# A change to a kernel

A Trainium2 kernel in raw Bass. Each change is traced through the code before it is run; then its result is given, and at the end why.

## The inputs

From the reference program:

~~~python
kernel_name = 'mk_flamingo_gated_d1_seqx_r4_9f9e9b'
~~~

The reference program's inputs, by name, type and shape:

~~~text
x: float32 [4, 1024, 256]
ctx_1024: float32 [4, 154, 256]
g_xattn: float32 [1]
g_ffn: float32 [1]
L0_xattn_Wq: float32 [256, 256]
L0_xattn_bq: float32 [256]
L0_xattn_Wk: float32 [256, 256]
L0_xattn_bk: float32 [256]
L0_xattn_Wv: float32 [256, 256]
L0_xattn_bv: float32 [256]
L0_xattn_Wo: float32 [256, 256]
L0_xattn_bo: float32 [256]
L0_ffn_W1: float32 [256, 1024]
L0_ffn_b1: float32 [1024]
L0_ffn_A1: float32 [3, 256, 8]
L0_ffn_B1: float32 [3, 8, 1024]
L0_ffn_R1: float32 [256, 3]
L0_ffn_W2: float32 [1024, 256]
L0_ffn_b2: float32 [256]
L0_ffn_A2: float32 [3, 1024, 8]
L0_ffn_B2: float32 [3, 8, 256]
L0_ffn_R2: float32 [1024, 3]
~~~

## The kernel

This version passes the check below. Parts that the changes do not touch are left out, as marked.

~~~python
from contextlib import ExitStack
import numpy as np
import concourse.bass as bass
from concourse import mybir
F32 = mybir.dt.float32
F32R = mybir.dt.float32r
ACT = mybir.ActivationFunctionType
ALU = mybir.AluOpType
AX = mybir.AxisListType
B, T, E, S, H = 4, 1024, 256, 154, 16
D = E // H
HID, NE, R = 1024, 3, 8
P = 128
CH = 512
UB = T // CH
TT = CH // P
FT = E // P
HT = HID // P
NG = H // 2
NQ = H // 4
SR = S - P
ZC = 28
NL = NE * R
W2N = E + ZC
HR = 64
KM = 6
LR = 96
# ... lines 28 to 31 left out
        self.sem, self.per = sem, per
    def at(self, n, k=None):
        return self.per * n + (self.per if k is None else k)
def build(nc, x, ctx_in, wq, wkv, wo, w1, w2, a1, lora, tables, turns, out):
    with ExitStack() as stack:
        def sb(name, shape, dt=F32):
            return stack.enter_context(nc.sbuf_tensor(name, shape, dt))
        def count(name, per):
            return Count(stack.enter_context(nc.semaphore(name)), per)
        x_ln = sb("x_ln", [P, TT, E])
        x1 = sb("x1", [P, 2, TT, E])
        xn = sb("xn", [P, TT, E])
        xT_hi = sb("xT_hi", [P, FT, CH], F32R)
        xT_lo = sb("xT_lo", [P, FT, CH], F32R)
# ... lines 46 to 50 left out
        qT = sb("qT", [P, NG, CH], F32R)
        max_t = sb("max_t", [P, TT, 2, H // 2], F32R)
        max_f = split[0:H // 2, NQ * 512:].rearrange("p (f t) -> p f t", f=2)
        probs = sb("probs", [P, 8, CH])
        probs_r = sb("probs_r", [P, NQ, CH])
        q_c, q_s = probs[:, 0:2, :], probs[:, 2:4, :]
        qh = probs[:, 4:6, :].bitcast(F32R)
        ql = q_c.bitcast(F32R)
# ... lines 59 to 61 left out
        wq_hi, wq_lo = (sb(f"wq_{n}", [P, FT, E], F32R) for n in ("hi", "lo"))
        wkv_sb = sb("wkv_sb", [P, FT, 2 * E])
        wo_hi, wo_lo = (sb(f"wo_{n}", [P, 2, E], F32R) for n in ("hi", "lo"))
        a1_sb = sb("a1_sb", [P, FT, 32])
        w1_hi, w1_lo = (sb(f"w1_{n}", [P, FT, HID], F32R) for n in ("hi", "lo"))
        w2_hi, w2_lo = (sb(f"w2_{n}", [P, HT, W2N], F32R) for n in ("hi", "lo"))
        lora_sb = sb("lora_sb", [LR, HID + E], F32R)
        km = sb("km", [P, NG, 2, S], F32R)
        kr = sb("kr", [P, NG * (P + 32)], F32R)
        v_sb = sb("v_sb", [P, H, 32])
        vr_sb = sb("vr_sb", [P, 4, 32])
# ... lines 73 to 78 stand in the diff
        turn = sb("turn", [P, UB, 2, CH])
        ident_r = sb("ident_r", [P, P], F32R)
# ... lines 81 to 86 left out
        half = sb("half", [P, TT])
        eps = sb("eps", [P, TT])
        pace = sb("pace", [P, 1])
        gate = sb("gate", [P, 2])
# ... lines 91 to 106 left out
        bv_b, bo_b = cols(E), cols(E)
        g_b, bk_c, bq_c = cols(2), cols(2), cols(2)
        psX = stack.enter_context(nc.psum_tensor("psX", [P, 4, CH], F32))
        psF = stack.enter_context(nc.psum_tensor("psF", [P, 3, CH], F32))
        psO = stack.enter_context(nc.psum_tensor("psO", [P, CH], F32))
# ... lines 112 to 133 left out
        tab_loaded = count("tab_loaded", 16)
# ... lines 135 to 138 left out
        w_lo = {n: count(f"{n}_lo", 1) for n in w_loaded}
        const_p = count("const_p", 1)
        const_v = count("const_v", 1)
        gate_ready = count("gate_ready", 1)
        gbo_ready = count("gbo_ready", 1)
        ln1_stat, ln1_agg = count("ln1_stat", TT), count("ln1_agg", TT)
        ln1_eps, ln1_rstd, ln1_out = count("ln1_eps", 1), count("ln1_rstd", 2), count("ln1_out", TT)
# ... lines 146 to 149 left out
        xT_ps, xT_lo_s = count("xT_ps", FT), count("xT_lo_s", FT)
        xT_hi_a, xT_hi_v = count("xT_hi_a", 1), count("xT_hi_v", 1)
        x2T_ps, x2T_hi_s, x2T_lo_s = count("x2T_ps", FT), count("x2T_hi_s", FT), count("x2T_lo_s", FT)
# ... lines 153 to 158 stand in the diff
        maxT_s, max_rows = ([count(f"{n}{f}", per) for f in range(2)] for n, per in (("maxT_s", 1), ("max_rows", 16)))
        sc_ps, sc_exp = count("sc_ps", 10), count("sc_exp", 10)
        pv_ps, pv_t = count("pv_ps", NQ), count("pv_t", NQ)
# ... lines 162 to 173 left out
        k_high_s, k_low_s = count("k_high_s", 1), count("k_low_s", 1)
        k_rows, kr_rows = count("k_rows", 192), count("kr_rows", 192)
# ... lines 176 to 178 left out
        out_d = out.rearrange("b (u p k) e -> b u p k e", u=UB, k=TT)
        q6, q7 = probs[:, 6, :], probs[:, 7, :]
# ... lines 181 to 188 stand in the diff
                  {"w1": (w1_hi, w1_lo), "wo": (wo_hi, wo_lo), "w2": (w2_hi, w2_lo),
                   "wq": (wq_hi, wq_lo)}.items()}
        halves["w2a"], halves["w2b"] = ([t[:, 0:n_w2] for t in halves["w2"]], [t[:, n_w2:] for t in halves["w2"]])
        halves["lora1"], halves["lora2"] = ([t, t[64:LR, :]] for t in (lora_sb[:, 0:HID], lora_sb[:, HID:HID + E]))
        def low_args(n):
            hi, lo = halves[n]
# ... lines 195 to 202 stand in the diff
            return (k_lo if t == 2 else k_hi)[HR * hh:HR * hh + HR, s, :].bitcast(F32)
        def km_dst(t, s, hh):
            return km[HR * hh + 2 * t + s:HR * hh + HR:8, :, hh, :].bitcast(F32)
        def rest_blocks(rows):
            return kr[rows, :].rearrange("p (g z) -> p g z", z=P + 32)[:, :, 0:SR]
        def kr_dst(t, s, hh):
            return rest_blocks(slice(HR * hh + 2 * t + s, HR * hh + HR, 8)).bitcast(F32)
        block = stack.enter_context(nc.Block())
        @block.sync
        def _(sp):
            sp.dma_start(x_ln[:, :, :], x_d[0, 0]).then_inc(x_loaded.sem, 16)
# ... lines 214 to 227 stand in the diff
                    sp.dma_start(q_dst(0, s), probs[:, 4 + s, :]).then_inc(q_rows.sem, 16)
                sp.dma_start(qT[KM::HR, :, :].bitcast(F32), zero[:, :].bitcast(F32)).then_inc(q_rows.sem, 16)
                for s in range(2):
                    sp.wait_ge(q_lo.sem, q_lo.at(c, s + 1))
                    sp.dma_start(q_dst(1, s), probs[:, s, :]).then_inc(q_rows.sem, 16)
            def rows_of_keys(b):
                if b:
# ... lines 235 to 241 stand in the diff
            def rows_of_rest_keys(b):
                if b == 0:
                    sp.wait_ge(kr_init.sem, 2)
                for t, s, hh in key_parts(range(3)):
                    sp.dma_start(kr_dst(t, s, hh), key_src(t, s, hh)[:, P:S]).then_inc(kr_rows.sem, 16)
            def rows_of_maxima(c):
                for f in range(2):
                    sp.wait_ge(maxT_s[f].sem, maxT_s[f].at(c))
                    sp.dma_start(qT[KM::HR, 4 * f:4 * f + 4, :].bitcast(F32),
# ... lines 251 to 260 stand in the diff
            rows_of_maxima(0)
            for c in range(1, B * UB):
                if c % 2 == 0:
                    rows_of_keys(c // 2)
                rows_of_queries(c)
# ... lines 266 to 269 left out
        def _(pool):
# ... lines 271 to 274 left out
            nc.gpsimd.memset(half[:, :], -0.5).then_inc(const_p.sem, 1)
# ... lines 276 to 283 left out
            def rstd(which, agg, eps_s, out_s, c):
# ... lines 285 to 292 left out
                nc.gpsimd.tensor_tensor(ln_b[:, which, :], ln_n[:, which, :], ln_r[:, which, :],
                                        ALU.mult).then_inc(out_s.sem, 1)
            def residual_base(b, u):
                pool.wait_ge(x1_loaded[u].sem, x1_loaded[u].at(b))
                for k in range(TT):
                    ins = nc.gpsimd.tensor_tensor(x1[:, u, k], x1[:, u, k], bo_b, ALU.add)
                ins.then_inc(xb_ready.sem, 1)
            def stage_low(n):
                pool.wait_ge(w_hi[n].sem, 1)
                nc.gpsimd.tensor_tensor(**low_args(n)).then_inc(w_lo[n].sem, 1)
            def step(b, u, first=False, last=False):
                c = 2 * b + u
                if not first:
                    rstd(1, ln2_agg, ln2_eps, ln2_rstd, c - 1)
# ... lines 307 to 323 stand in the diff
                step(b, 0)
                step(b, 1)
# ... lines 326 to 329 left out
        def _(act):
            def copy(out_ap, in_ap, **kw):
                return nc.scalar.activation(out_ap, in_ap, ACT.Copy, **kw)
            def stage_high(n):
                act.wait_ge(w_loaded[n].sem, 16)
                copy(halves[n][0], staged[n]).then_inc(w_hi[n].sem, 1)
            def heads_high(c, f2):
                act.wait_ge(o_back.sem, o_back.at(c, f2 + 1))
                copy(oT_hi[:, f2, :], o_t[:, f2, 1, :]).then_inc(o_hi.sem, 1)
# ... lines 339 to 341 left out
            def load(b, u, c):
                act.wait_ge(ln1_out.sem, ln1_out.at(c - 1))
                act.dma_start(x_ln[:, :, :], x_d[b, u]).then_inc(x_loaded.sem, 16)
            def reload(b, u, c, full):
# ... lines 346 to 353 stand in the diff
                act.dma_start(ctx_sb[:, 0, :], ctx_in[b, 0:P]).then_inc(ctx_loaded.sem, 16)
                act.dma_start(ctx_sb[0:SR, 1, :], ctx_in[b, P:S]).then_inc(ctx_loaded.sem, 16)
            def xT_high(c):
                act.wait_ge(xT_ps.sem, xT_ps.at(c, 1))
                copy(xT_hi[:, 0, :], psF[:, 1, :]).then_inc(xT_hi_a.sem, 1)
            def x2T_high(d, bank=2):
                for f in range(FT):
                    act.wait_ge(x2T_ps.sem, x2T_ps.at(d, f + 1))
                    copy(xT_hi[:, f, :], psX[:, bank + f, :]).then_inc(x2T_hi_s.sem, 1)
            def ctx_copy(b):
                act.wait_ge(ctxT_ps.sem, ctxT_ps.at(b))
                copy(ctxT[:, :, :], psF[:, 0, 0:2 * S].rearrange("p (f s) -> p f s", f=FT)).then_inc(ctxT_s.sem, 1)
# ... lines 366 to 372 left out
            def key_constants():
                act.wait_ge(const_p.sem, 2)
                one = [ident_0[:, HR * hh + KM:HR * hh + KM + 1].unsqueeze(2) for hh in range(2)]
                for hh in range(2):
                    copy(km[:, :, hh, :], one[hh].to_broadcast([P, NG, S])).then_inc(km_init.sem, 1)
                act.wait_ge(kr_zero.sem, 1)
                for hh in range(2):
                    rows = slice(HR * hh, HR * hh + HR)
                    copy(rest_blocks(rows), one[hh][rows].to_broadcast([HR, NG, SR])).then_inc(kr_init.sem, 1)
            def key_high(b):
                act.wait_ge(k_rot.sem, k_rot.at(b))
                copy(k_hi[:, :, :], k_c[:, :, :]).then_inc(k_high_s.sem, 1)
            def rows_of_keys(b):
                if b:
                    act.wait_ge(sc_ps.sem, sc_ps.at(2 * b - 1))
                act.wait_ge(km_init.sem, 2)
# ... lines 389 to 404 stand in the diff
                nc.scalar.activation(h_hi[:, m, :], hidden_bank(d, m), ACT.Relu).then_inc(w1_hi_s.sem, 1)
            def maxima_copy(c):
                act.wait_ge(maxT_ps.sem, maxT_ps.at(c, 1))
                copy(max_f[:, 0, :], psO[0:H // 2, :], scale=-1.0).then_inc(maxT_s[0].sem, 1)
# ... lines 409 to 412 left out
            def gate2_copy(e, pr):
                act.wait_ge(z2T_ps.sem, z2T_ps.at(e, pr + 1))
                copy(zT[:, 256 * pr:256 * pr + 256], psO[0:LR, 0:256]).then_inc(z2T_s.sem, 1)
# ... lines 416 to 418 left out
            def gate1_copy(d):
                act.wait_ge(z1T_ps.sem, z1T_ps.at(d))
                copy(zT[:, :], psO[0:LR, :]).then_inc(z1T_s.sem, 1)
            def step(b, u, first=False, second=False, last=False):
                c = 2 * b + u
                d, e = c - 1, c - 2
                full = not first and not second
                if full and not last:
# ... lines 427 to 433 stand in the diff
                    gate2_exp(e, 0)
                if full:
                    gate2_copy(e, 0)
                if not first:
                    normalise(1, x1[:, 1 - u], d, ln2_rstd, ln2_out_a, (xT_ps, c), range(2))
# ... lines 439 to 443 left out
                if not first:
                    gate1_exp(d)
                    gate1_copy(d)
                    for m in range(HT):
# ... lines 448 to 452 left out
                        if m == 5 and not last:
                            normalise(0, x_ln, c + 1, ln1_rstd, ln1_out, (x2T_ps, d))
# ... lines 455 to 469 stand in the diff
                        dst = probs_r[:, n:n + 2, :]
                    else:
# ... lines 472 to 477 stand in the diff
                        if u == 1:
                            ctx_copy(b + 1)
# ... lines 480 to 488 left out
                    heads_high(c, 1)
            act.dma_start(ctx_0[:, 0, :], ctx_in[0, 0:P]).then_inc(ctx_loaded.sem, 16)
# ... lines 491 to 505 stand in the diff
            for b in range(1, B - 1):
# ... lines 507 to 530 left out
        def _(dve):
# ... lines 532 to 560 left out
            def gates_weigh(v, e, n, i, K, e_done):
# ... lines 562 to 579 left out
                V.tensor_tensor(zs[:, K, 32:32 + NL], zg[:, K], zs[:, K, 0:NL].bitcast(F32),
                                ALU.subtract).then_inc(v.sem, 1)
            def residual(d, u):
                for j in range(2):
# ... lines 584 to 586 left out
                    V.scalar_tensor_tensor(out=x1[:, u, 2 * j:2 * j + 2, :],
                                           in0=psX[:, j, :].rearrange("p (k e) -> p k e", k=2),
                                           scalar=gate[:, 0:1], in1=x1[:, u, 2 * j:2 * j + 2, :],
                                           op0=ALU.mult, op1=ALU.add).then_inc(x1_s.sem, 1)
            def xT_split(c):
                dve.wait_ge(xT_ps.sem, xT_ps.at(c))
                V.tensor_copy(xT_hi[:, 1, :], psF[:, 2, :]).then_inc(xT_hi_v.sem, 1)
                for f, hi_s in ((1, xT_hi_v), (0, xT_hi_a)):
# ... lines 595 to 600 stand in the diff
                    V.tensor_tensor(xT_lo[:, f, :], psX[:, bank + f, :], xT_hi[:, f, :].bitcast(F32),
                                    ALU.subtract).then_inc(x2T_lo_s.sem, 1)
            def q_products(c, u):
                dve.wait_ge(turn_loaded.sem, turn_loaded.at(u))
                for s in range(2):
                    dve.wait_ge(q_ps.sem, q_ps.at(c, s + 1))
                    for dst, w in ((q_c, s), (q_s, 1 - s)):
                        V.scalar_tensor_tensor(out=dst[:, w, :], in0=q_bank(c, s), scalar=bq_c[:, s:s + 1],
                                               in1=turn[:, u, w ^ s, :], op0=ALU.add, op1=ALU.mult).then_inc(q_prod.sem, 1)
            def q_turn(c):
                dve.wait_ge(q_prod.sem, q_prod.at(c))
                for s, op in enumerate((ALU.subtract, ALU.add)):
                    V.tensor_tensor(q_c[:, s, :], q_c[:, s, :], q_s[:, s, :], op).then_inc(q_rot.sem, 1)
            def q_low(c, parts=range(2)):
                for s in parts:
                    dve.wait_ge(q_hi.sem, q_hi.at(c, s + 1))
                    V.tensor_tensor(ql[:, s, :], q_c[:, s, :], qh[:, s, :].bitcast(F32), ALU.subtract).then_inc(q_lo.sem, 1)
            def values_bias(b):
                dve.wait_ge(v_ps.sem, v_ps.at(b))
                V.tensor_tensor(v_sb[:, :, 0:D], psF[:, 2, 0:E].rearrange("p (h d) -> p h d", d=D),
                                bv_b.rearrange("p (h d) -> p h d", d=D), ALU.add).then_inc(v_evac.sem, 1)
                for j in range(4):
                    q = slice(32 * j, 32 * j + SR)
                    own = slice(4 * D * j, 4 * D * j + 4 * D)
                    V.tensor_tensor(vr_sb[q, :, 0:D],
                                    psF[q, 2, E:E + 4 * D].rearrange("p (j d) -> p j d", d=D),
                                    bv_b[q, own].rearrange("p (j d) -> p j d", d=D),
                                    ALU.add).then_inc(v_evac.sem, 1)
            def key_products(b):
                if b == 0:
                    dve.wait_ge(tab_loaded.sem, 16)
                dve.wait_ge(k_ps.sem, k_ps.at(b))
                for s in range(2):
                    for dst, w in ((k_c, s), (k_s, 1 - s)):
                        V.scalar_tensor_tensor(out=dst[:, w, :], in0=key_bank(b)[:, s, :], scalar=bk_c[:, s:s + 1],
                                               in1=turn_k[:, w ^ s, :], op0=ALU.add, op1=ALU.mult).then_inc(k_prod.sem, 1)
            def key_turn(b):
                dve.wait_ge(k_prod.sem, k_prod.at(b))
                for s, op in enumerate((ALU.subtract, ALU.add)):
                    V.tensor_tensor(k_c[:, s, :], k_c[:, s, :], k_s[:, s, :], op).then_inc(k_rot.sem, 1)
            def key_low(b):
                dve.wait_ge(k_high_s.sem, k_high_s.at(b))
                V.tensor_tensor(k_lo[:, :, :], k_c[:, :, :], k_hi[:, :, :].bitcast(F32), ALU.subtract).then_inc(k_low_s.sem, 1)
            def h_low(d, m):
                dve.wait_ge(w1_hi_s.sem, w1_hi_s.at(d, m + 1))
                V.scalar_tensor_tensor(out=h_lo[:, m, :], in0=hidden_bank(d, m), scalar=0.0,
# ... lines 647 to 653 stand in the diff
                                AX.X, ALU.max).then_inc(max_red.sem, 1)
            def copy_z2(d, k):
                n = (2, 3, 1, 4)[k] if d is LAST - 1 else (1, 2, 4, 3)[k] if d is LAST else k + 1
                dve.wait_ge(w2_ps.sem, w2_ps.at(d, n))
                z = psX[:, 2, 0:ZC] if d is LAST and k == 3 else out_bank(d, k)[:, E:W2N]
                V.tensor_copy(zc[:, k, 0:ZC], z).then_inc(g2_c.sem, 1)
            def gates2(d, pr):
                dve.wait_ge(g2_c.sem, g2_c.at(d, 3 if d is LAST - 1 and pr == 0 else 2 * pr + 2))
# ... lines 662 to 664 left out
            def finish(d, u, k):
                dve.wait_ge(y_ps.sem, y_ps.at(d, k + 1))
                V.scalar_tensor_tensor(out=x1[:, u, k, :], in0=out_bank(d, k)[:, 0:E], scalar=gate[:, 1:2],
                                       in1=x1[:, u, k, :], op0=ALU.mult, op1=ALU.add).then_inc(y_out.sem, 1)
# ... lines 669 to 683 left out
            def head_low(c, f2):
                dve.wait_ge(o_hi.sem, o_hi.at(c, f2 + 1))
                V.tensor_tensor(oT_lo[:, f2, :], o_t[:, f2, 1, :], oT_hi[:, f2, :].bitcast(F32),
                                ALU.subtract).then_inc(o_lo.sem, 1)
# ... lines 688 to 693 left out
            def gates1_weigh(d):
                gates_weigh(g1_v, g1_e, d, 1, slice(0, TT), g1_e.at(d))
# ... lines 696 to 699 left out
            def step(b, u, first=False, second=False, last=False):
                c = 2 * b + u
# ... lines 702 to 710 stand in the diff
                    head_blocks(d, 2)
                    head_blocks(d, 3)
                    head_norm(d, 1)
                    head_back(d, 1)
                    if second:
                        head_low(d, 1)
                        q_products(c, u)
                        q_turn(c)
                    else:
# ... lines 720 to 726 stand in the diff
                if full:
                    copy_z2(e, 0)
# ... lines 729 to 752 left out
                    gates2(e, 1)
                if first:
# ... lines 755 to 760 stand in the diff
                    if full:
                        finish(e, u, 2)
# ... lines 763 to 767 left out
                    for m in range(HT):
                        if m < HT - 1:
                            reduce_max(c, 2 * m + 3)
                        if m == HT - 2:
                            h_low(d, m - 1)
                            maxima_copy(c)
                        if m != HT - 3:
                            h_low(d, m)
                        if m < HT - 2:
                            reduce_max(c, 2 * m + 4)
# ... lines 778 to 784 stand in the diff
                head_blocks(c, 0)
                head_blocks(c, 1)
                head_norm(c, 0)
                head_back(c, 0)
                if u == 1 and not last:
                    key_low(b + 1)
                head_low(c, 0)
                if not last and not first:
                    q_products(c + 1, 1 - u)
# ... lines 794 to 796 left out
            dve.wait_ge(v_zero.sem, 1)
            V.memset(v_sb[:, :, DSEL:DSEL + 1], 1.0)
# ... lines 799 to 812 stand in the diff
                step(b, 0)
                step(b, 1)
# ... lines 815 to 851 left out
        def _(pe):
            mm = nc.tensor.matmul
            ident = ident_r[:, :].bitcast(F32)
            def tokens(k):
                return slice(P * k, P * k + P)
            def transpose_x(c, banks, src_s, ps, steady=False):
                pe.wait_ge(src_s.sem, src_s.at(c))
                for f in range(FT):
                    if steady:
                        pe.wait_ge(w1_lo_s.sem, w1_lo_s.at(c - 2, HT - 1 + f))
                    for k in range(TT):
                        ins = nc.tensor.transpose(banks[:, f, tokens(k)], xn[:, k, P * f:P * f + P], ident)
                    ins.then_inc(ps.sem, 1)
            def transpose_x2(d, bank=2):
                for n, k in enumerate((0, 2, 1, 3)):
                    done = ln2_out_v if k >= 2 else ln2_out_a
                    pe.wait_ge(done.sem, done.at(d, k % 2 + 1))
                    for f in range(FT):
                        ins = nc.tensor.transpose(psX[:, bank + f, tokens(k)], xn[:, k, P * f:P * f + P], ident)
                        if n == TT - 1:
                            ins.then_inc(x2T_ps.sem, 1)
            def ctx_transposed(b, src):
                pe.wait_ge(ctx_loaded.sem, ctx_loaded.at(b))
                for f in range(FT):
                    nc.tensor.transpose(psF[:, 0, S * f:S * f + P], src[:, 0, P * f:P * f + P], ident)
# ... lines 877 to 888 stand in the diff
                        for f in range(FT):
                            ins = mm(q_bank(c, s), w[:, f, P * s:P * s + P], a[:, f, :], start=n == 0, stop=n == 5)
                            n += 1
                    ins.then_inc(q_ps.sem, 1)
            def project_out(d, c, second):
                if c is not None and not second:
                    pe.wait_ge(q_prod.sem, q_prod.at(c))
                if second:
                    pe.wait_ge(w_lo["wo"].sem, 1)
                pe.wait_ge(o_hi.sem, o_hi.at(d))
                pe.wait_ge(o_lo.sem, o_lo.at(d))
                for k in range(TT):
                    o_ps = psX[:, k // 2, E * (k % 2):E * (k % 2) + E]
                    n = 0
                    for a, w in ((oT_hi, wo_hi), (oT_lo, wo_hi), (oT_hi, wo_lo)):
                        for f in range(2):
                            ins = mm(o_ps, a[:, f, tokens(k)], w[:, f, :], start=n == 0, stop=n == 5)
# ... lines 906 to 908 left out
            def project_k(b):
                pe.wait_ge(ctxT_s.sem, ctxT_s.at(b))
                for s in range(2):
                    for f in range(FT):
                        ins = mm(key_bank(b)[:, s, :], wkv_sb[:, f, P * s:P * s + P], ctxT[:, f, :],
# ... lines 914 to 944 left out
            def lora1_operand(d):
                pe.wait_ge(g1_v.sem, g1_v.at(d))
                o_ps = psO[0:LR, :].rearrange("r (j k p) -> r k j p", j=4, k=TT)
                for k in range(TT):
                    ins = nc.tensor.transpose(o_ps[:, k].bitcast(F32R), zs[:, k, :], ident_r[:, :])
                ins.then_inc(z1T_ps.sem, 1)
            def hidden_main(d, m, second=False, first=0, end=6):
# ... lines 952 to 963 left out
                ops = [(a, w, f) for a, w in ((xT_hi, w1_hi), (xT_lo, w1_hi), (xT_hi, w1_lo)) for f in range(FT)]
                for n in range(first, end):
                    a, w, f = ops[n]
                    mm(hidden_bank(d, m), w[:, f, P * m:P * m + P], a[:, f, :], start=n == 0, stop=False)
            def hidden_lora(d, m):
                if m == 0:
# ... lines 970 to 978 stand in the diff
                if i >= 2:
                    pe.wait_ge(max_red.sem, max_red.at(c, i - 1))
                for g in range(4 * half + 2 * j, 4 * half + 2 * j + 2):
                    ins = mm(psX[:, g % 4, 0:2 * S].rearrange("p (h s) -> p h s", h=2), qT[:, g, tokens(k)],
                             km[:, g, :, 0:S], start=True, stop=True)
                ins.then_inc(max_ps.sem, 1)
            def out_tile(d, k, m0=0, m1=HT):
# ... lines 986 to 990 left out
                cs = slice(0, E if k == 3 and d is LAST else W2N)
                for m in range(m0, m1):
# ... lines 993 to 995 left out
                    for i, (a, w) in enumerate(((h_hi, w2_hi), (h_lo, w2_hi), (h_hi, w2_lo))):
                        ins = mm(out_bank(d, k)[:, cs], a[:, m, tokens(k)], w[:, m, cs],
# ... lines 998 to 1000 left out
            def last_routes():
                for m in range(HT):
                    for i, (a, w) in enumerate(((h_hi, w2_hi), (h_lo, w2_hi), (h_hi, w2_lo))):
                        ins = mm(psX[:, 2, 0:ZC], a[:, m, tokens(3)], w[:, m, E:W2N],
                                 start=m == 0 and i == 0, stop=m == HT - 1 and i == 2)
                ins.then_inc(w2_ps.sem, 1)
            def lora2_operand(d, pr):
# ... lines 1008 to 1010 left out
                for j in range(2):
                    ins = nc.tensor.transpose(psO[0:LR, tokens(j)].bitcast(F32R), zs[:, 2 * pr + j, :], ident_r[:, :])
                ins.then_inc(z2T_ps.sem, 1)
            def out_lora(d, pr):
                pe.wait_ge(z2T_s.sem, z2T_s.at(d, pr + 1))
                for k in (2 * pr, 2 * pr + 1):
# ... lines 1017 to 1023 stand in the diff
                    pe.wait_ge(z1T_s.sem, z1T_s.at(c - 1))
                for k in range(TT):
                    ins = nc.tensor.transpose(psO[0:H // 2, tokens(k)].bitcast(F32R), max_t[:, k, half, :], ident_r[:, :])
                ins.then_inc(maxT_ps.sem, 1)
            def scores(c, i):
                if i < 2:
                    pe.wait_ge(max_red.sem, max_red.at(c, 15 + i))
# ... lines 1031 to 1037 left out
                if kind == "rest":
                    for k in range(4):
                        for hh in range(2):
                            rows = slice(HR * hh, HR * hh + HR)
                            o = (P + 32) * (2 * n + k) - 32 * k
                            ins = mm(psX[:, 2 * (1 - i % 2) + hh, :], kr[rows, o:o + P], qT[rows, 2 * n + k, :],
                                     start=k == 0, stop=k == 3)
                else:
                    for hh in range(2):
                        rows = slice(HR * hh, HR * hh + HR)
# ... lines 1048 to 1053 left out
            def values_rest(c, pair, first, last):
# ... lines 1055 to 1059 left out
                for block in range(4):
                    for r in (2 * pair, 2 * pair + 1):
                        j, rows = place(r, block), slice(32 * r, 32 * r + 32)
                        mm(pv_bank(r)[32 * j:32 * j + 32, :], vr_sb[rows, j, :], probs_r[rows, block, :],
                           start=pair == 1 or block >= 2, stop=pair == 0 and block < 2)
            def values(c, part, first=False):
# ... lines 1066 to 1070 left out
                for n in (2 * part, 2 * part + 1):
                    p = MAIN_PAIRS[n]
                    for hh in range(2):
                        r = p % 4
                        j = place(r, 2 * (p // 4) + hh)
                        ins = mm(pv_bank(r)[32 * j:32 * j + 32, :], v_sb[:, 4 * r + j, :], probs[:, 2 * (n % 4) + hh, :],
                                 start=part == 0, stop=part > 0)
                ins.then_inc(pv_ps.sem, 1)
            def step(b, u, first=False, second=False, last=False):
                c = 2 * b + u
# ... lines 1081 to 1087 stand in the diff
                    pe.wait_ge(pv_t.sem, pv_t.at(d, 2))
                    out_tile(e, 0)
# ... lines 1090 to 1095 left out
                if full:
                    lora2_operand(e, 0)
                    out_tile(e, 2, 0, HT // 2)
                    out_lora(e, 0)
                    out_tile(e, 2, HT // 2, HT)
                    out_tile(e, 3, 0, HT - 2)
# ... lines 1102 to 1108 stand in the diff
                        pe.wait_ge(q_prod.sem, q_prod.at(c))
                    transpose_x2(d)
                    if full:
                        out_tile(e, 3, HT - 2, HT)
# ... lines 1113 to 1170 left out
                if last:
                    out_tile(LAST - 1, 2, 5, 8)
# ... lines 1173 to 1187 stand in the diff
                step(b, 0)
                step(b, 1)
# ... lines 1190 to 1227 left out
MAIN_PAIRS = (0, 1, 4, 5, 2, 3, 6, 7)
LAST = B * UB - 1
# ... lines 1230 to 1260 left out
    wq = i["L0_xattn_Wq"].T[:, perm_q].reshape(FT, P, E).transpose(1, 0, 2).reshape(P, -1)
    wkv = _np.concatenate([i["L0_xattn_Wk"].T[:, perm_q], i["L0_xattn_Wv"].T[:, perm_v]], 1)
    wo = i["L0_xattn_Wo"].T[perm_v].reshape(2, 2, 4, D, E).transpose(2, 1, 3, 0, 4).reshape(P, -1)
    w1 = i["L0_ffn_W1"].reshape(FT, P, HID).transpose(1, 0, 2).reshape(P, -1)
# ... lines 1265 to 1272 left out
    lo = _np.concatenate([i["L0_ffn_B1"].reshape(NL, HID), i["L0_ffn_B2"].reshape(NL, E)], 1)
# ... lines 1274 to 1280 left out
    rows = _np.concatenate([i["L0_xattn_bv"][perm_v], i["L0_xattn_bo"], i["g_xattn"], i["g_ffn"]])
# ... lines 1282 to 1292 left out
~~~

## The check

Each version is built for the chip and then run in the instruction-level simulator with its race detector on. The run must end, and the outputs must be finite and agree with the reference within bounds. A version can fail by a data race, a semaphore race, a deadlock, NaN or inf, wrong values, a read of memory that it has not written, or a refusal by the build. The simulator fills memory that was never written with NaN and refuses most reads of bytes that still belong to an earlier tile.

## Change 1, to the kernel above

~~~diff
--- before.py
+++ after.py
@@ -73,6 +73,7 @@
         k_c, k_s = sb("k_c", [P, 2, S]), sb("k_s", [P, 2, S])
         k_hi, k_lo = sb("k_hi", [P, 2, S], F32R), sb("k_lo", [P, 2, S], F32R)
         zero = sb("zero", [2 * NG, CH], F32R)
+        w2_raw = sb("w2_raw", [P, (HT - 1) * W2N])
         ctx_sb = sb("ctx_sb", [P, 2, E])
         ctxT = sb("ctxT", [P, FT, S])
         tab = sb("tab", [P, tables.shape[1]])
@@ -153,6 +154,9 @@
         q_ps, q_prod, q_rot = count("q_ps", 2), count("q_prod", 4), count("q_rot", 2)
         q_zero = count("q_zero", 1)
         q_hi, q_lo, q_rows = count("q_hi", 2), count("q_lo", 2), count("q_rows", 112)
+        fx_ps, fx_hi_a, fx_hi_v, fx_lo = (count(f"fx_{n}", per) for n, per in (("ps", FT), ("hi_a", 1), ("hi_v", 1), ("lo", FT)))
+        fq_ps, fq_prod, fq_rot = count("fq_ps", 2), count("fq_prod", 4), count("fq_rot", 2)
+        fq_hi, fq_lo, fq_rows = count("fq_hi", 2), count("fq_lo", 2), count("fq_rows", 96)
         turn_loaded = count("turn_loaded", 16)
         max_ps, max_red = count("max_ps", TT * NG // 2), count("max_red", TT * NG // 2)
         maxT_ps = count("maxT_ps", 2)
@@ -181,8 +185,8 @@
         flat_h = heads_t[:, :, :, :].rearrange("p a b c -> p (a b c)")
         x1_0, x1_1 = (x1[:, u, :, :].rearrange("p k e -> p (k e)") for u in range(UB))
         n_w2 = (HT - 1) * W2N
-        staged = {"wq": q6, "wo": x1_1[:, 0:2 * E], "w1": flat_h, "w2a": flat_h[:, 0:n_w2],
-                  "w2b": q6[:, 0:W2N], "lora1": x1_0[0:LR, :], "lora2": q7[0:LR, 256:256 + E]}
+        staged = {"wq": q6, "wo": x1_1[:, 0:2 * E], "w1": flat_h, "w2a": w2_raw[:, :],
+                  "w2b": x1_1[:, 2 * E:2 * E + W2N], "lora1": x1_0[0:LR, :], "lora2": q7[0:LR, 256:256 + E]}
         ident_0 = q7[:, 128:256]
         ctx_0 = probs_r[:, 3, :].rearrange("p (a e) -> p a e", a=2)
         halves = {n: [t[:, :, :].rearrange("p a b -> p (a b)") for t in pair] for n, pair in
@@ -195,8 +199,16 @@
             if n in ("lora1", "lora2"):
                 return dict(out=lo, in0=staged[n][64:LR, :], in1=hi[64:LR, :].bitcast(F32), op=ALU.subtract)
             return dict(out=lo, in0=staged[n], in1=hi.bitcast(F32), op=ALU.subtract)
-        def q_dst(t, s):
-            return qT[2 * t + s::8, :, :].bitcast(F32)
+        def q_dst(t, s, cs=slice(0, CH)):
+            return qT[2 * t + s::8, :, cs].bitcast(F32)
+        def part(h):
+            return slice(CH // 2 * h, CH // 2 * h + CH // 2)
+        def first_xT(h, f):
+            return psX[:, 2 + f, 0:CH // 2] if h else psF[:, 1 + f, 0:CH // 2]
+        def max_unit(c, i):
+            if c == 0:
+                return i % 8 // 4, 2 * (i // 8) + i % 4 // 2, 1 - i % 2
+            return i // 8, i % 8 // 2, 1 - i % 2
         def key_parts(terms):
             return [(t, s, hh) for t in terms for s in range(2) for hh in range(2)]
         def key_src(t, s, hh):
@@ -214,14 +226,21 @@
             def stage(n, src):
                 sp.dma_start(staged[n], src).then_inc(w_loaded[n].sem, 16)
             sp.dma_start(wkv_sb[:, :, :], wkv.rearrange("(f p) n -> p f n", p=P)).then_inc(wkv_loaded.sem, 16)
+            stage("wq", wq)
             sp.dma_start(tab[:, :], tables).then_inc(tab_loaded.sem, 16)
-            stage("wq", wq)
             sp.dma_start(turn[:, 0], turns[0]).then_inc(turn_loaded.sem, 16)
             stage("w1", w1)
             stage("wo", wo)
             sp.dma_start(a1_sb[:, :, :], a1.rearrange("p (f z) -> p f z", f=FT)).then_inc(a1_loaded.sem, 16)
             stage("lora1", lora[:, 0:HID])
             stage("lora2", lora[:, HID:HID + E])
+            def first_rows(h, hi, lo, rows):
+                for s in range(2):
+                    sp.wait_ge(hi.sem, s + 1)
+                    sp.dma_start(q_dst(0, s, part(h)), probs[:, 4 + s, part(h)]).then_inc(rows.sem, 16)
+                for s in range(2):
+                    sp.wait_ge(lo.sem, s + 1)
+                    sp.dma_start(q_dst(1, s, part(h)), probs[:, s, part(h)]).then_inc(rows.sem, 16)
             def rows_of_queries(c):
                 for s in range(2):
                     sp.wait_ge(q_hi.sem, q_hi.at(c, s + 1))
@@ -235,7 +254,7 @@
                     sp.wait_ge(sc_ps.sem, sc_ps.at(2 * b - 1))
                 else:
                     sp.wait_ge(km_init.sem, 2)
-                for t, s, hh in key_parts((0, 2)):
+                for t, s, hh in key_parts((0, 2))[0:8 if b else 6]:
                     done = k_low_s if t == 2 else k_high_s
                     sp.wait_ge(done.sem, done.at(b))
                     sp.dma_start(km_dst(t, s, hh), key_src(t, s, hh)).then_inc(k_rows.sem, 16)
@@ -251,10 +270,9 @@
                                  max_f[:, f, :].bitcast(F32)).then_inc(max_rows[f].sem, 16)
             rows_of_keys(0)
             sp.wait_ge(q_zero.sem, 1)
-            rows_of_queries(0)
-            sp.wait_ge(w_lo["w1"].sem, 1)
+            first_rows(0, fq_hi, fq_lo, fq_rows)
+            first_rows(1, q_hi, q_lo, q_rows)
             stage("w2a", w2[:, 0:n_w2])
-            sp.wait_ge(w_lo["wq"].sem, 1)
             stage("w2b", w2[:, n_w2:n_w2 + W2N])
             sp.dma_start(turn[:, 1], turns[1]).then_inc(turn_loaded.sem, 16)
             rows_of_rest_keys(0)
@@ -307,17 +325,17 @@
                 if not last:
                     rstd(0, ln1_agg, ln1_eps, ln1_rstd, c + 1)
                 if first:
-                    for n in ("wo", "lora1", "lora2"):
+                    pool.wait_ge(q_lo.sem, q_lo.at(0))
+                    for n in ("w1", "wo", "lora1", "lora2"):
                         stage_low(n)
                         pool.wait_ge(w_lo[n].sem, 1)
                     stage_low("w2a")
                     stage_low("w2b")
+                    pool.wait_ge(gbo_ready.sem, 1)
                 residual_base(b, u)
             rstd(0, ln1_agg, ln1_eps, ln1_rstd, 0)
             nc.gpsimd.memset(zero[:, :].bitcast(F32), 0.0)
             nc.gpsimd.memset(qT[:, :, :].bitcast(F32), 0.0).then_inc(q_zero.sem, 1)
-            stage_low("w1")
-            pool.wait_ge(gbo_ready.sem, 1)
             step(0, 0, first=True)
             step(0, 1)
             for b in range(1, B - 1):
@@ -346,8 +364,8 @@
                 if full:
                     act.wait_ge(stored.sem, stored.at(c - 2))
                 else:
-                    n = "wo" if u else "lora1"
-                    act.wait_ge(w_lo[n].sem, 1)
+                    for n in ("wo", "w2b") if u else ("lora1",):
+                        act.wait_ge(w_lo[n].sem, 1)
                 act.dma_start(x1[:, u], x_d[b, u]).then_inc(x1_loaded[u].sem, 16)
             def load_ctx(b):
                 act.wait_ge(ctxT_ps.sem, ctxT_ps.at(b - 1))
@@ -389,16 +407,28 @@
                 act.wait_ge(k_high_s.sem, k_high_s.at(b))
                 for t, s, hh in key_parts((1,)):
                     act.dma_start(km_dst(t, s, hh), key_src(t, s, hh)).then_inc(k_rows.sem, 16)
-            def q_high(c, first):
-                if not first:
-                    act.wait_ge(pv_ps.sem, pv_ps.at(c - 1))
+                if b == 0:
+                    act.wait_ge(k_low_s.sem, 1)
+                    for t, s, hh in key_parts((2,))[2:4]:
+                        act.dma_start(km_dst(t, s, hh), key_src(t, s, hh)).then_inc(k_rows.sem, 16)
+            def first_xT_high(h, ps, done):
+                act.wait_ge(ps.sem, 1)
+                copy(xT_hi[:, 0, part(h)], first_xT(h, 0)).then_inc(done.sem, 1)
+            def first_q_high(h, rot, done, rows):
+                for s in range(2):
+                    act.wait_ge(rot.sem, s + 1)
+                    copy(qh[:, s, part(h)], q_c[:, s, part(h)]).then_inc(done.sem, 1)
+                act.wait_ge(q_zero.sem, 1)
+                for s in range(2):
+                    act.wait_ge(done.sem, s + 1)
+                    act.dma_start(q_dst(2, s, part(h)), probs[:, 4 + s, part(h)]).then_inc(rows.sem, 16)
+            def q_high(c):
+                act.wait_ge(pv_ps.sem, pv_ps.at(c - 1))
                 for s in range(2):
                     act.wait_ge(q_rot.sem, q_rot.at(c, s + 1))
                     copy(qh[:, s, :], q_c[:, s, :]).then_inc(q_hi.sem, 1)
                 for s in range(2):
                     act.wait_ge(q_hi.sem, q_hi.at(c, s + 1))
-                    if first and s == 0:
-                        act.wait_ge(q_zero.sem, 1)
                     act.dma_start(q_dst(2, s), probs[:, 4 + s, :]).then_inc(q_rows.sem, 16)
             def relu(d, m):
                 act.wait_ge(w1_ps.sem, w1_ps.at(d, m + 1))
@@ -427,7 +457,11 @@
                     load(b + u, 1 - u, c + 1)
                 if second:
                     heads_high(d, 1)
-                q_high(c, first)
+                if first:
+                    first_q_high(0, fq_rot, fq_hi, fq_rows)
+                    first_q_high(1, q_rot, q_hi, q_rows)
+                else:
+                    q_high(c)
                 if not first and not second:
                     heads_high(d, 1)
                 if full:
@@ -455,15 +489,14 @@
                         if m == 4 and u == 1 and not last:
                             load_ctx(b + 1)
                 else:
-                    for n in ("wo", "lora1", "lora2"):
+                    for n in ("w1", "wo", "lora1", "lora2"):
                         stage_high(n)
                     normalise(0, x_ln, c + 1, ln1_rstd, ln1_out, (xT_ps, c))
+                    act.wait_ge(tab_loaded.sem, 16)
+                    nc.scalar.activation(gate[:, :], g_b, ACT.Tanh).then_inc(gate_ready.sem, 1)
                     for n in ("w2a", "w2b"):
                         stage_high(n)
                     maxima_copy(c)
-                if first:
-                    for n in ("w2b", "lora2"):
-                        act.wait_ge(w_lo[n].sem, 1)
                 for i, (kind, n) in enumerate(SCORE_STEPS):
                     act.wait_ge(sc_ps.sem, sc_ps.at(c, i + 1))
                     if kind == "rest":
@@ -472,6 +505,8 @@
                         dst = probs[:, n % 8:n % 8 + 2, :]
                         if n >= 8:
                             act.wait_ge(pv_ps.sem, pv_ps.at(c, n // 4 - 1))
+                        elif first and n == 6:
+                            act.wait_ge(w_lo["lora2"].sem, 1)
                     nc.scalar.activation(dst, psX[:, 2 * (1 - i % 2):2 * (1 - i % 2) + 2, :], ACT.Exp).then_inc(sc_exp.sem, 1)
                     if i == 2 and not last:
                         xT_high(c + 1)
@@ -491,15 +526,13 @@
             act.dma_start(ctx_0[0:SR, 1, :], ctx_in[0, P:S]).then_inc(ctx_loaded.sem, 16)
             key_constants()
             ctx_copy(0)
+            stage_high("wq")
             normalise(0, x_ln, 0, ln1_rstd, ln1_out, None)
+            first_xT_high(0, fx_ps, fx_hi_a)
             load(0, 1, 1)
-            stage_high("wq")
+            first_xT_high(1, xT_ps, xT_hi_a)
             key_high(0)
-            xT_high(0)
-            act.wait_ge(tab_loaded.sem, 16)
-            nc.scalar.activation(gate[:, :], g_b, ACT.Tanh).then_inc(gate_ready.sem, 1)
             rows_of_keys(0)
-            stage_high("w1")
             step(0, 0, first=True)
             load(1, 0, 2)
             step(0, 1, second=True)
@@ -595,6 +628,29 @@
                     dve.wait_ge(hi_s.sem, hi_s.at(c))
                     V.tensor_tensor(xT_lo[:, f, :], psF[:, 1 + f, :], xT_hi[:, f, :].bitcast(F32),
                                     ALU.subtract).then_inc(xT_lo_s.sem, 1)
+            def first_xT_split(h, ps, hi_a, hi_v, lo):
+                dve.wait_ge(ps.sem, 2)
+                V.tensor_copy(xT_hi[:, 1, part(h)], first_xT(h, 1)).then_inc(hi_v.sem, 1)
+                for f, hi_s in ((1, hi_v), (0, hi_a)):
+                    dve.wait_ge(hi_s.sem, 1)
+                    V.tensor_tensor(xT_lo[:, f, part(h)], first_xT(h, f), xT_hi[:, f, part(h)].bitcast(F32),
+                                    ALU.subtract).then_inc(lo.sem, 1)
+            def first_products(h, s, ps, prod):
+                dve.wait_ge(turn_loaded.sem, turn_loaded.at(0))
+                dve.wait_ge(ps.sem, s + 1)
+                for dst, w in ((q_c, s), (q_s, 1 - s)):
+                    V.scalar_tensor_tensor(out=dst[:, w, part(h)], in0=psX[:, 2 * h + s, 0:CH // 2],
+                                           scalar=bq_c[:, s:s + 1], in1=turn[:, 0, w ^ s, part(h)],
+                                           op0=ALU.add, op1=ALU.mult).then_inc(prod.sem, 1)
+            def first_turn(h, prod, rot):
+                dve.wait_ge(prod.sem, 4)
+                for s, op in enumerate((ALU.subtract, ALU.add)):
+                    V.tensor_tensor(q_c[:, s, part(h)], q_c[:, s, part(h)], q_s[:, s, part(h)], op).then_inc(rot.sem, 1)
+            def first_low(h, hi, lo):
+                for s in range(2):
+                    dve.wait_ge(hi.sem, s + 1)
+                    V.tensor_tensor(ql[:, s, part(h)], q_c[:, s, part(h)], qh[:, s, part(h)].bitcast(F32),
+                                    ALU.subtract).then_inc(lo.sem, 1)
             def x2T_low(d, bank=2):
                 for f in range(FT):
                     dve.wait_ge(x2T_hi_s.sem, x2T_hi_s.at(d, f + 1))
@@ -647,7 +703,7 @@
                                        in1=h_hi[:, m, :].bitcast(F32), op0=ALU.max,
                                        op1=ALU.subtract).then_inc(w1_lo_s.sem, 1)
             def reduce_max(c, i):
-                half, k, j = i // 8, i % 8 // 2, 1 - i % 2
+                half, k, j = max_unit(c, i)
                 dve.wait_ge(max_ps.sem, max_ps.at(c, i + 1))
                 V.tensor_reduce(max_t[:, k, half, :].rearrange("p (h g) -> p g h", h=2)[:, 2 * j:2 * j + 2, :],
                                 psX[:, 2 * j:2 * j + 2, 0:2 * S].rearrange("p g (h s) -> p g h s", h=2),
@@ -702,9 +758,14 @@
                 d, e = c - 1, c - 2
                 full = not first and not second
                 if first:
-                    q_products(c, u)
-                    q_turn(c)
-                    q_low(c)
+                    first_products(0, 0, fq_ps, fq_prod)
+                    first_products(0, 1, fq_ps, fq_prod)
+                    first_turn(0, fq_prod, fq_rot)
+                    first_products(1, 0, q_ps, q_prod)
+                    first_low(0, fq_hi, fq_lo)
+                    first_products(1, 1, q_ps, q_prod)
+                    first_turn(1, q_prod, q_rot)
+                    first_low(1, q_hi, q_lo)
                 else:
                     if not second:
                         q_turn(c)
@@ -720,7 +781,7 @@
                         q_low(c, (0,))
                         head_low(d, 1)
                         q_low(c, (1,))
-                if u == 0:
+                if u == 0 and not first:
                     values_bias(b)
                 if first:
                     ln1_stats(c + 1)
@@ -755,6 +816,9 @@
                     for i in range(16):
                         reduce_max(c, i)
                     maxima_copy(c)
+                    values_bias(b)
+                    dve.wait_ge(gate_ready.sem, 1)
+                    V.tensor_scalar(bo_b, bo_b, gate[:, 0:1], None, ALU.mult).then_inc(gbo_ready.sem, 1)
                 else:
                     gates1_shift(d)
                     reduce_max(c, 0)
@@ -778,7 +842,7 @@
                 if not last:
                     xT_split(c + 1)
                 if first:
-                    dve.wait_ge(w_lo["w2a"].sem, 1)
+                    dve.wait_ge(w_lo["w1"].sem, 1)
                 if u == 1 and not last:
                     key_products(b + 1)
                     key_turn(b + 1)
@@ -799,14 +863,13 @@
             for j in range(4):
                 ins = V.memset(vr_sb[32 * j:32 * j + SR, :, DSEL:DSEL + 1], 1.0)
             ins.then_inc(const_v.sem, 1)
-            key_products(0)
-            key_turn(0)
-            key_low(0)
             dve.wait_ge(w_hi["wq"].sem, 1)
             V.tensor_tensor(**low_args("wq")).then_inc(w_lo["wq"].sem, 1)
-            xT_split(0)
-            dve.wait_ge(gate_ready.sem, 1)
-            V.tensor_scalar(bo_b, bo_b, gate[:, 0:1], None, ALU.mult).then_inc(gbo_ready.sem, 1)
+            key_products(0)
+            first_xT_split(0, fx_ps, fx_hi_a, fx_hi_v, fx_lo)
+            key_turn(0)
+            first_xT_split(1, xT_ps, xT_hi_a, xT_hi_v, xT_lo_s)
+            key_low(0)
             step(0, 0, first=True)
             step(0, 1, second=True)
             for b in range(1, B - 1):
@@ -877,12 +940,32 @@
                     ins = nc.tensor.transpose(psF[:, 0, S * f + P:S * f + S], src[0:SR, 1, P * f:P * f + P],
                                               ident[0:SR, 0:SR])
                 ins.then_inc(ctxT_ps.sem, 1)
-            def project_q(c, first):
+            def first_transposes(h, ps):
+                pe.wait_ge(ln1_out.sem, ln1_out.at(0, 2 * h + 2))
+                for f in range(FT):
+                    for k in range(2):
+                        ins = nc.tensor.transpose(first_xT(h, f)[:, tokens(k)], xn[:, 2 * h + k, P * f:P * f + P], ident)
+                    ins.then_inc(ps.sem, 1)
+            def first_project_q(h, hi_a, hi_v, lo, ps):
+                pe.wait_ge(hi_a.sem, 1)
+                pe.wait_ge(hi_v.sem, 1)
+                pe.wait_ge(w_lo["wq"].sem, 1)
+                if h:
+                    pe.wait_ge(lo.sem, 2)
+                for s in range(2):
+                    n = 0
+                    for a, w in ((xT_hi, wq_hi), (xT_hi, wq_lo), (xT_lo, wq_hi)):
+                        if a is xT_lo and h == 0 and s == 0:
+                            pe.wait_ge(lo.sem, 2)
+                        for f in range(FT):
+                            ins = mm(psX[:, 2 * h + s, 0:CH // 2], w[:, f, P * s:P * s + P], a[:, f, part(h)],
+                                     start=n == 0, stop=n == 5)
+                            n += 1
+                    ins.then_inc(ps.sem, 1)
+            def project_q(c):
                 pe.wait_ge(xT_hi_a.sem, xT_hi_a.at(c))
                 pe.wait_ge(xT_hi_v.sem, xT_hi_v.at(c))
                 pe.wait_ge(xT_lo_s.sem, xT_lo_s.at(c))
-                if first:
-                    pe.wait_ge(w_lo["wq"].sem, 1)
                 for s in range(2):
                     n = 0
                     for a, w in ((xT_hi, wq_hi), (xT_lo, wq_hi), (xT_hi, wq_lo)):
@@ -970,9 +1053,13 @@
                     pe.wait_ge(z1T_s.sem, z1T_s.at(d))
                 mm(hidden_bank(d, m), lora_sb[:, P * m:P * m + P], zT[:, :], start=False, stop=True).then_inc(w1_ps.sem, 1)
             def max_scores(c, i):
-                half, k, j = i // 8, i % 8 // 2, 1 - i % 2
+                half, k, j = max_unit(c, i)
+                if i == 0 and c == 0:
+                    pe.wait_ge(q_prod.sem, q_prod.at(0))
+                    pe.wait_ge(fq_rows.sem, 96)
+                elif i == (0 if c else 8):
+                    pe.wait_ge(q_rows.sem, q_rows.at(c, 96))
                 if i == 0:
-                    pe.wait_ge(q_rows.sem, q_rows.at(c))
                     pe.wait_ge(k_rows.sem, k_rows.at(c // 2))
                 if i == 1 and c:
                     pe.wait_ge(g1_v.sem, g1_v.at(c - 1, 1))
@@ -1017,7 +1104,7 @@
                     mm(out_bank(d, k)[:, 0:E], zT[:, tokens(k)], lora_sb[:, HID:HID + E], start=False, stop=True,
                        skip_group_check=True).then_inc(y_ps.sem, 1)
             def max_transposed(c, half, first):
-                pe.wait_ge(max_red.sem, max_red.at(c, 8 * half + 8))
+                pe.wait_ge(max_red.sem, max_red.at(c, 16 if half else 12 if first else 8))
                 if half:
                     pe.wait_ge(maxT_s[0].sem, maxT_s[0].at(c))
                 elif not first:
@@ -1081,7 +1168,8 @@
                 d, e = c - 1, c - 2
                 full = not first and not second
                 if first:
-                    project_q(c, first)
+                    first_project_q(0, fx_hi_a, fx_hi_v, fx_lo, fq_ps)
+                    first_project_q(1, xT_hi_a, xT_hi_v, xT_lo_s, q_ps)
                 if u == 0:
                     project_v(b)
                 if full:
@@ -1102,7 +1190,7 @@
                 if first:
                     for i in range(16):
                         max_scores(c, i)
-                        if i == 9:
+                        if i == 13:
                             max_transposed(c, 0, first)
                 else:
                     if second:
@@ -1173,15 +1261,16 @@
                 values(c, 2)
                 if not last and not first:
                     pe.wait_ge(sc_exp.sem, sc_exp.at(c, 9))
-                    project_q(c + 1, False)
+                    project_q(c + 1)
                 values(c, 3)
                 if first:
-                    project_q(c + 1, False)
+                    project_q(c + 1)
             pe.wait_ge(const_v.sem, 1)
             ctx_transposed(0, ctx_0)
             pe.wait_ge(wkv_loaded.sem, 16)
             project_k(0)
-            transpose_x(0, psF[:, 1:3, :], ln1_out, xT_ps)
+            first_transposes(0, fx_ps)
+            first_transposes(1, xT_ps)
             step(0, 0, first=True)
             step(0, 1, second=True)
             for b in range(1, B - 1):
~~~

### Trace

1. Hunks in order.
- SBUF: adds `w2_raw` [128, 7*284].
- Semaphores: adds four fx and six fq counts.
- `staged`: w2a moves to `w2_raw`, w2b to `x1_1[:, 512:796]`.
- Helpers: `q_dst` gains columns; `part`, `first_xT`, `max_unit` are new.
- SP: wq load moves earlier, `first_rows` runs twice, key parts are cut to 6 for b=0, and the waits before w2a and w2b go.
- Pool: w1 low moves after `q_lo`; the `gbo_ready` wait moves later.
- ACT: `reload` waits wo and w2b; two k_lo DMAs are added; half-width xT and q copies; Tanh is moved; an lora2 wait comes at n==6.
- DVE: half-width splits and products; `values_bias(0)` and the bo_b scaling go after the maxima; the w2a wait becomes w1.
- PE: half transposes and projections, new unit order, `max_transposed` at i==13.

2. Space. `w2_raw` adds 1988*4 = 7952 bytes per partition. Visible tensors are large: qT 16384, probs 16384, w1 pair 16384, w2 pair 18176. Lines 46 to 50, 59 to 61 and 81 to 86 are left out, so no total can be formed. This remains a residual risk, since the old code reused buffers for staging.

3. Staging. w2b lands in x1_1 floats 512..795; wo holds 0..511, so they are disjoint. The load that overwrites both is `act.dma_start(x1[:, u]...)`, behind `for n in ("wo", "w2b") if u`. w2a has a private buffer, so dropping the w1 wait is harmless. flat_h still carries w1, and DVE now waits `w_lo["w1"]` ahead of `head_blocks(c, 0)`. q6 carries only wq, and its low pass ends before any projection. q7 carries lora2; main step n=6 writes probs 6:8 and waits `w_lo["lora2"]`. Main n is even: `n // 4 - 1` gives 1 for n=8 and 10, which matches part 0. No staged reader seen is overtaken.

4. Do the q row counts still add up? `q_rows` has per=112 but c=0 now gives SP 4*16 + ACT 2*16 = 96. The wait is `q_rows.at(c, 96)` = 112c+96. c=0: 96 of 96. c=1: 208, supplied 96+112. c=7: 880, supplied 96+7*112 = 880. The first half gives `fq_rows` 64+32 = 96, the value awaited. Rows 6 and 70 for c=0 come from the qT memset, guarded by `q_zero` on both queues. Whether a hidden line waits the full `q_rows.at(c)` is not shown.

5. Key rows: SP issues t=0 (4) and t=2,s=0 (2); ACT issues t=1 (4) and `[2:4]`, which is t=2,s=1 (2). That is 12*16 = 192, with no part twice. ACT waits `k_low_s` before the last two.

6. Start cycle? ACT: wq high, normalise, first_xT_high(0), load, first_xT_high(1), key_high. DVE: wq low, key_products, split(0), key_turn, split(1), key_low. split(0) needs fx_hi_a, which ACT gives before it needs `k_rot`; split(1) needs xT_hi_a, also before key_high. `rows_of_keys(0)` then needs key_low, whose own wait is only on key_high. PE needs ln1_out 2, then 4. The chain moves.

7. PSUM for the first step. Half 0 transposes use psF 1,2; half 1 uses psX 2,3. ACT reads f=0 while DVE copies f=1, and DVE touches f=0 only after hi_a, so banks stay apart. `first_project_q(0)` writes psX 0,1. `first_project_q(1)` overwrites psX 2,3 after `lo.sem >= 2`, when both subtractions from those banks are over, and hi_a. The 256-column groups each take one bank. A new question is `key_bank(0)`: half 1 transposes follow `project_k(0)` with no wait for `key_products(0)`. If it were psX 2,3 this would race; if psX 0,1, `hi_v` orders it, because DVE is FIFO and key_products comes first. Its definition is left out.

8. In-place q work: products write q_c/q_s columns of one half; `first_low(0)` rewrites only columns 0..255 while half 1 products write 256..511. Each rot/hi/lo wait is 1 then 2 on counts of 2; prod is 4 of 4. PE at i=0 waits `q_prod.at(0)` = 4, so psX banks 2,3 are read out, and 0,1 earlier on DVE.

9. `max_unit` for c=0: i 0-3 half 0 k 0,1; 4-7 half 1 k 0,1; 8-11 half 0 k 2,3; 12-15 half 1 k 2,3. Half 1 token columns are first read at i=8, where `q_rows` is awaited. j still alternates, so banks 2,3 then 0,1 and the i-1 wait hold. Half 0 is complete after 12 reductions; `max_transposed` waits 12, after unit 13. Maxima row DMA f=0 then writes groups 0..3 while units 14, 15 read groups 4..7. Disjoint.

10. DMA shapes: `q_dst` half is [16, 8, 256] against [128, 256], equal counts, and the same form as `km_dst` with its source. Zero-width or partition stepping in later dims does not occur.

11. Pool and gate: Pool waits q_lo 2, then w1, wo, lora1, lora2, w2a, w2b, then `gbo_ready`. ACT makes all w_hi values and Tanh before its scores. DVE reaches bo_b after maxima_copy, which needs PE half 1 transposes, which need ACT `maxT_s[0]`, after w2b high. w2b high needs only SP staging after first_rows. No ring. bo_b is scaled before `residual_base`.

12. Moved `values_bias(0)`: it reads psF bank 2. PE later transposes x for c=1 into psF 1:3. Previously the max_red waits implied that the read was over; now it follows `maxima_copy(c)`. An explicit `v_evac` wait on PE would close it, and v_sb's readers need one too; these are in the left-out lines 1055-1059, 1066-1070 or 1113-1170. Nothing printed shows a missing wait, nor a present one. This is the largest open place.

13. Signatures: `q_high(c)` and `project_q(c)` match every printed call. The inner parameter `part` in `values` shadows the helper, but is used there as a number. Ten more semaphores are small against the 256 on the core, of which some are reserved.

14. Weighing: every printed count, bank and buffer closes. The riskiest new access is the psX 2,3 overwrite by the second projection half, closed by `pe.wait_ge(lo.sem, 2)`. Open are the `values_bias` move (a race), `key_bank(0)`, and space. The forecast is a pass, with a data race as the main alternative.

Verdict before the run: it passes the check (chance of passing: 62 in 100).

### Result

The version passed the check. It also gave the right result on a Trainium2 chip.

## Why change 1 passed

A near version failed with a data race:

~~~text
PsumBankConflict: PSUM bank conflict (core 0): PE WRITE(psX) and the earlier DVE READ(psX) both use PSUM bank 2, partitions 0-31, and nothing orders them: the earlier instruction is DVE instruction #28 and engine PE is only synchronized with DVE instructions through #26.
Prior Instruction I-1326 : DVE TensorTensor wait:S[xT_hi_a]>=1 out=[dt.float32r@xT_lo_set+256:[[1024, 128], [1, 256]]] in=[dt.float32@psX_set+1024:[[2048, 128], [1, 256]], dt.float32@xT_hi_set+256:[[1024, 128], [1, 256]]] op=AluOpType.subtract  update:S[xT_lo_s]++1
[cut]
~~~

From that version to this one:

~~~diff
--- before.py
+++ after.py
@@ -951,8 +951,10 @@
                 pe.wait_ge(hi_v.sem, 1)
                 pe.wait_ge(w_lo["wq"].sem, 1)
+                if h:
+                    pe.wait_ge(lo.sem, 2)
                 for s in range(2):
                     n = 0
                     for a, w in ((xT_hi, wq_hi), (xT_hi, wq_lo), (xT_lo, wq_hi)):
-                        if a is xT_lo and s == 0:
+                        if a is xT_lo and h == 0 and s == 0:
                             pe.wait_ge(lo.sem, 2)
                         for f in range(FT):
~~~

The easiest place to break is psX banks 2 and 3. `first_xT` puts the second half's transposes there (`psX[:, 2 + f, 0:CH // 2]`), and `first_project_q` writes its result to the same banks (`psX[:, 2 * h + s, 0:CH // 2]`). DVE's `first_xT_split(1, ...)` still reads them for the subtractions, f=1 first and f=0 last.

`hi_a` and `hi_v` report only the high copies. Two subtractions follow, and `lo.sem` reaches 2 when both have completed. The passing code waits `if h: pe.wait_ge(lo.sem, 2)` before any matmul of that half.

The near version waited only on reaching `xT_lo`, after four `xT_hi` matmuls into bank 2. Its message names that pair: a PE write of psX against DVE #28, a subtract from `psX_set+1024` (bank 2) that updates `xT_lo_s`. PE was synchronized only through #26, likely the copy that raises `hi_v`.

Half 0 may wait later, because its source is psF 1 and 2 and its output psX 0 and 1.

The message gives the missing order. The Trainium skill's PSUM page says two engines on one bank and quadrant at once collide, and that PSUM must be guarded by bank and quadrant (by bank is the simple version), not by address. The chip run of this version gave the right result; the near version on a chip is not run.

The trace in hindsight. The forecast was right. Step 7 decided it: it found the psX 2,3 overwrite and the `lo.sem` wait, and step 14 named it the riskiest access.

Step 3, "its low pass ends before any projection", is false: `project_k(0)` waits `ctxT_s` and has no wait on `w_lo["wq"]`; in the printed PE code only `first_project_q` has it.

Step 11, "w2b high needs only SP staging after first_rows", is false: in ACT's queue it also stands behind `normalise(0, x_ln, c + 1, ...)` and the `tab_loaded` wait.

Steps 2, 7 (`key_bank(0)`) and 12 rested on left-out lines. The build settles the space doubt. The checker reported no race for `key_bank(0)` or `values_bias(0)`, though the definition of `key_bank` and the lines that order `values_bias(0)` remain unseen.

To carry over. When a PSUM bank that holds transposes is reused as a matmul output, check that PE waits for the last read of that bank, here the low subtraction, before the first matmul and not merely before the matmul that consumes its result.
